# A change to a kernel

A Trainium2 kernel in raw Bass for eight cores. Each change is traced through the code before it is run; then its result is given, and at the end why.

## The inputs

From the reference program:

~~~python
kernel_name = 'mk_sandwich_d1_jaxref_1024_bd904d'
def setup_inputs(seed: int = 0):
    np.random.seed(seed)
    _w = jnp.asarray
    def _L0_attn_setup():
        import jax, jax.numpy as jnp
        import numpy as np
        B, N, E = (2, 2048, 1024)
        H, D = (16, 64)
        BASE = 10000.0
        EPS = 1e-05
        def _lrpe(x, offset=0):
            x = jax.nn.silu(x)
            b, n, h, d = x.shape
            inv_freq = BASE ** (-(jnp.arange(d // 2, dtype=jnp.float32) * 2.0) / d)
            pos = jnp.arange(n, dtype=jnp.float32) + offset
            ang = pos[:, None] * inv_freq[None, :]
            cos = jnp.cos(ang)[None, :, None, :].astype(x.dtype)
            sin = jnp.sin(ang)[None, :, None, :].astype(x.dtype)
            x1, x2 = (x[..., :d // 2], x[..., d // 2:])
            return jnp.concatenate([x1 * cos - x2 * sin, x1 * sin + x2 * cos], axis=-1)
        key = jax.random.key(seed)
        ks = jax.random.split(key, 8)
        std = 0.02
        return {'x': jax.random.normal(ks[0], (B, N, E), dtype=jnp.float32), 'Wq': jax.random.normal(ks[1], (E, E), dtype=jnp.float32) * std, 'Wk': jax.random.normal(ks[2], (E, E), dtype=jnp.float32) * std, 'Wv': jax.random.normal(ks[3], (E, E), dtype=jnp.float32) * std, 'Wo': jax.random.normal(ks[4], (E, E), dtype=jnp.float32) * std, 'Wg1': jax.random.normal(ks[5], (E, D), dtype=jnp.float32) * std, 'Wg2': jax.random.normal(ks[6], (D, E), dtype=jnp.float32) * std, 'gamma': jnp.ones((E,), dtype=jnp.float32), 'beta': jnp.zeros((E,), dtype=jnp.float32)}
    _L0_attn_in = _L0_attn_setup()
    def _L0_ffn_setup():
        import jax, jax.numpy as jnp
        import numpy as np
        B, F, D, H, E, K = (4, 2048, 1024, 2048, 8, 2)
        key = jax.random.key(seed)
        ks = jax.random.split(key, 9)
        sc = lambda k, shape, fan_in: jax.random.normal(k, shape, jnp.float32) * fan_in ** (-0.5)
        return {'x': jax.random.normal(ks[0], (B, F, D), jnp.float32), 'rw1': sc(ks[1], (D, D), D), 'rb1': jnp.zeros((D,), jnp.float32), 'rw2': sc(ks[2], (D, E), D), 'rb2': jnp.zeros((E,), jnp.float32), 'ew1': sc(ks[3], (E, D, H), D), 'eb1': jnp.zeros((E, H), jnp.float32), 'ew2': sc(ks[4], (E, H, D), H), 'eb2': jnp.zeros((E, D), jnp.float32)}
    _L0_ffn_in = _L0_ffn_setup()
    _d = {
        "L0_attn_x": _L0_attn_in["x"],
        "L0_attn_Wq": _L0_attn_in["Wq"],
        "L0_attn_Wk": _L0_attn_in["Wk"],
        "L0_attn_Wv": _L0_attn_in["Wv"],
        "L0_attn_Wo": _L0_attn_in["Wo"],
        "L0_attn_Wg1": _L0_attn_in["Wg1"],
        "L0_attn_Wg2": _L0_attn_in["Wg2"],
        "L0_attn_gamma": _L0_attn_in["gamma"],
        "L0_attn_beta": _L0_attn_in["beta"],
        "L0_ffn_rw1": _L0_ffn_in["rw1"],
        "L0_ffn_rb1": _L0_ffn_in["rb1"],
        "L0_ffn_rw2": _L0_ffn_in["rw2"],
        "L0_ffn_rb2": _L0_ffn_in["rb2"],
        "L0_ffn_ew1": _L0_ffn_in["ew1"],
        "L0_ffn_eb1": _L0_ffn_in["eb1"],
        "L0_ffn_ew2": _L0_ffn_in["ew2"],
        "L0_ffn_eb2": _L0_ffn_in["eb2"],
    }
    _x0 = _d["L0_attn_x"]
    _d["L0_attn_x"] = jax.random.normal(jax.random.fold_in(jax.random.key(seed), 1), (8, 4096, 1024), dtype=_x0.dtype)
    del _x0
    return _d
~~~

## The kernel

This version passes the check below. Parts that the changes do not touch are left out, as marked.

~~~python
import numpy as np
import ml_dtypes
from contextlib import ExitStack
import concourse.bass as bass
import concourse.mybir as mybir
from concourse.bass_utils import run_bass_kernel_spmd
F32 = mybir.dt.float32
BF16 = mybir.dt.bfloat16
U32 = mybir.dt.uint32
AF = mybir.ActivationFunctionType
ALU = mybir.AluOpType
AX = mybir.AxisListType
NB, NTOK, E = 8, 4096, 1024
H, D = 16, 64
C = 128
NCH = NTOK // C
KT = E // 128
NEXP, DH = 8, 2048
KT2 = DH // 128
EPS = 1e-5
RBASE = 10000.0
UNIT = 128
TB = 2 * UNIT
NPAIR, NSINGLE = 32, 7
NBLK = NPAIR + NSINGLE
FIRST1 = 24
NCOL = NBLK + 1
NCAST = 7
NF32 = 12
PIECE = 16
NLATE = 2 * (NEXP - NCAST) * 128 // PIECE
NPAD = TB
NROW = NEXP * NTOK + NBLK * TB
NIT = NCH + 3
GROUPS = [(4 * g, 4) for g in range(7)] + [(28, 3), (31, 1)]
NG = len(GROUPS)
NX = 7
NT = 3
NL = 8
NS = 4
NY = 12
SKIP = 4096
# ... lines 43 to 56 left out
    def __init__(self, eng, sem):
        self.eng, self.sem, self.n = eng, sem, 0
    def done(self, inst):
        inst.then_inc(self.sem, 1)
        self.n += 1
    def wait(self):
        self.eng.wait_ge(self.sem, self.n)
def transpose_order():
    uses = [("ln", 0)]
    for i in range(NIT):
        for kind, c in (("t", i - 3), ("o", i - 2), ("ln", i + 1), ("q", i), ("k", i)):
            if 0 <= c < NCH and (kind, c) != ("ln", 0):
                uses.append((kind, c))
    return {use: n + 1 for n, use in enumerate(uses)}
def group_of(c):
    return next(g for g, (first, n) in enumerate(GROUPS) if first <= c < first + n)
def r1_tiles(i):
    if i < 6:
        return None, ()
    if i >= NCH:
        return 6 + i - NCH, range(4 if i == NCH else 0, KT)
    m = (i - 6) % 4 * 2
    return (i - 6) // 4, (m, m + 1)
def logits_group(i):
    if i > NCH:
        return 6 + i - NCH - 1
    return (i - 10) // 4 if i >= 10 and (i - 10) % 4 == 0 else None
def ranks_group(i):
    return (i - 11) // 4 if i >= 11 and (i - 11) % 4 == 0 and i < NCH else None
def ranks_late(i):
    return 6 + i - NCH - 1 if i > NCH else None
def count(n, buffers):
    return len(range(n, NCH, buffers))
def halves(b):
    return (1,) if FIRST1 <= b < NBLK - 1 and b % 2 == 0 else (0, 1)
def weights_of(b):
    return 1 if b == NBLK - 1 else b % 2
def upto(b):
    return sum(len(halves(n)) for n in range(b))
def nth(b, j):
    return upto(b) + halves(b).index(j) + 1
def pairs_upto(b):
    return sum(len(halves(n)) == 2 for n in range(b))
def user_of(b, j):
    return b - 1 if j in halves(b - 1) else b - 2
def half_no(b, j):
    return nth(b, j) - 1
def sums_before(b, n):
    return len(range(n, upto(b), NS))
def fetches(b):
    return sum(3 if n < NF32 else 1 for n in range(b + 1) if weights_of(n) == weights_of(b))
def same_parity(b):
    return sum(len(halves(n)) for n in range(b % 2, b + 1, 2))
TR = transpose_order()
def build():
    nc = bass.Bass("TRN2", target_bir_lowering=False)
    dt = nc.dram_tensor
    x = dt("x", [NTOK, E], F32, kind="ExternalInput")
    Wq = dt("Wq", [E, E], F32, kind="ExternalInput")
    Wk = dt("Wk", [E, E], F32, kind="ExternalInput")
# ... lines 117 to 121 left out
    beta_fm = dt("beta_fm", [128, KT], F32, kind="ExternalInput")
    rw1 = dt("rw1", [E, E], F32, kind="ExternalInput")
    rb1_fm = dt("rb1_fm", [128, KT], F32, kind="ExternalInput")
    rw2 = dt("rw2", [E, NEXP], F32, kind="ExternalInput")
    rb2_b = dt("rb2_b", [128, NEXP], F32, kind="ExternalInput")
    ew1 = dt("ew1", [NEXP * 128 * 2, KT * DH // 2], F32, kind="ExternalInput")
    eb1_rows = dt("eb1_rows", [NEXP * 128, KT2], F32, kind="ExternalInput")
    ew2 = dt("ew2", [NEXP * 128 * 2, KT2 * E // 2], F32, kind="ExternalInput")
    eb2 = dt("eb2", [NEXP, E], F32, kind="ExternalInput")
    cosr = dt("cosr", [C, NCH * 32], F32, kind="ExternalInput")
    sinr = dt("sinr", [C, NCH * 32], F32, kind="ExternalInput")
    triu_in = dt("triu", [C, C], F32, kind="ExternalInput")
    ltri_in = dt("ltri", [C, C], F32, kind="ExternalInput")
    ident_in = dt("ident", [C, C], F32, kind="ExternalInput")
    out = dt("out", [NTOK, E], F32, kind="ExternalOutput")
    x1s = dt("x1s", [NTOK, E], F32, kind="Internal")
    ts_ = dt("ts", [NTOK + NPAD, E], BF16, kind="Internal")
    ys = dt("ys", [NTOK + NPAD, E], F32, kind="Internal")
    slots = dt("slots", [NROW, 3], F32, kind="Internal")
    w1s = dt("w1s", [NEXP * 128, KT * DH], BF16, kind="Internal")
    w2s = dt("w2s", [NEXP * 128, KT2 * E], BF16, kind="Internal")
    with ExitStack() as ctx:
        def sb(name, shape, d):
            return ctx.enter_context(nc.sbuf_tensor(name, shape, d))
        def ps(name, shape, d):
            return ctx.enter_context(nc.psum_tensor(name, shape, d))
        def sem(name):
            return ctx.enter_context(nc.semaphore(name))
        half = KT * DH
        wA = sb("wA", [128, 2 * half], BF16)
        wB = sb("wB", [128, 2 * half], BF16)
        w1b = [wA[:, 0:half], wB[:, 0:half]]
        w2b = [wA[:, half:2 * half], wB[:, half:2 * half]]
        def square(w, n):
            return w[:, n * KT * E:(n + 1) * KT * E].rearrange("p (k n) -> p k n", k=KT)
        Wq_bf, Wk_bf, Wv_bf, Wo_bf = [square(wA, n) for n in range(4)]
        rw1_bf = square(wB, 0)
        tTb = wB[:, KT * E:KT * E + 2 * KT * 512].rearrange("p (a k t) -> p a k t", a=2, k=KT)
        r1b = wB[:, half:half + KT * 512].rearrange("p (k t) -> p k t", k=KT)
        x6 = wB[:, half + KT * 512:2 * half].bitcast(F32).rearrange("p (a n) -> p a n", a=6)
        x1h = [w.bitcast(F32).rearrange("p (a n) -> p a n", a=8)
               for w in (w1b[0], w2b[0], w1b[1])]
        scr = sb("scr", [128, 34 * 1024], BF16)
        def carver():
            taken = [0]
            def take(n, d=BF16):
                o, m = taken[0], n * (2 if d == F32 else 1)
                taken[0] = o + m
                v = scr[:, o:o + m]
                return v.bitcast(F32) if d == F32 else v
            return take
        take = carver()
        lnb = take(E)
        ln1T = take(KT * C).rearrange("p (k t) -> p k t", k=KT)
        qs, ks, rt = take(E, F32), take(E, F32), take(E, F32)
        qro = take(E)
        kro = [take(E), take(E)]
# ... lines 179 to 188 left out
        cosb, sinb = [angles[:, n * NCH * 32:(n + 1) * NCH * 32].rearrange(
            "p (c d) -> p c d", c=NCH) for n in range(2)]
        xb = [x6[:, n, :] for n in range(6)] + [take(E, F32)]
        Wg1_bf = take(KT * D).rearrange("p (k n) -> p k n", k=KT)
        rtk = take(E, F32)
        room = angles
        used = [0]
        def temp(n, d=F32):
            o = used[0]
            m = n if d == F32 else n // 2
            used[0] = o + m
            return room[:, o:o + m] if d == F32 else room[:, o:o + m].bitcast(d)
        cmp = temp(NEXP * 32, BF16).rearrange("p (x i) -> p x i", x=NEXP)
        nn = temp(2 * NEXP).rearrange("p (a x) -> p a x", a=2)
        Sn = temp(NEXP)
        cum = temp(2 * NEXP).rearrange("p (a x) -> p a x", a=2)
        wgt = temp(2 * NEXP).rearrange("p (a x) -> p a x", a=2)
        m1, qq = temp(1), temp(1)
        G = temp(2 * NCOL * 8, BF16).rearrange("p (a c x) -> p a c x", a=2, x=8)
        Gn = temp(2 * NCOL * 8, BF16).rearrange("p (a c x) -> p a c x", a=2, x=8)
        es = temp(2 * NCOL).rearrange("p (a c) -> p a c", a=2)
        ss = temp(2 * NCOL).rearrange("p (a c) -> p a c", a=2)
        isS, bey, ee, vv, tt, same, wf, raw, skip, wk = [temp(NCOL) for _ in range(10)]
        fS = temp(8)
        take = carver()
        xg = [take(2 * E).rearrange("p (a n) -> p a n", a=2) for _ in range(2)]
        xT = [take(KT * TB).rearrange("p (k t) -> p k t", k=KT) for _ in range(2)]
        hT = take(KT2 * TB).rearrange("p (k t) -> p k t", k=KT2)
        yo = [take(E, F32) for _ in range(2)]
        eb2b = [take(E, F32) for _ in range(2)]
        x1x = take(5 * E, F32).rearrange("p (a n) -> p a n", a=5)
        yo += [take(E, F32) for _ in range(2)]
        take = carver()
        yt = ([take(E, F32) for _ in range(4)] +
              [w2b[1].bitcast(F32)[:, n * E:(n + 1) * E] for n in range(8)])
        x1l = take(3 * E, F32).rearrange("p (a n) -> p a n", a=3)
        def x1_of(c):
            if c < 24:
                return x1h[c // 8][:, c % 8, :], c // 8
            return (x1x[:, c - 24, :], 3) if c < 29 else (x1l[:, c - 29, :], 4)
        def y_of(c):
            return yt[c] if c < NY else x1_of(c - NY)[0]
        Wg2_bf = sb("Wg2_bf", [D, E], BF16)
        g1b = sb("g1b", [D, C], BF16)
        identbf = sb("identbf", [C, C], BF16)
        ltri = sb("ltri_sb", [C, C], BF16)
        ones128 = sb("ones128", [128, 128], BF16)
        trium = sb("trium", [C, C], F32)
        gamma_sb = sb("gamma_sb", [128, KT], F32)
        beta_sb = sb("beta_sb", [128, KT], F32)
        mhalf = sb("mhalf", [128, 1], F32)
        st = sb("st", [128, 4, 2, 6], F32)
        mv = sb("mv", [128, 4, 2], F32)
        ve = sb("ve", [128, 4, 2], F32)
        rs = sb("rs", [128, 4, 2], F32)
        nm3 = sb("nm3", [128, NCH], F32)
        X, O, A, X1 = range(4)
# ... lines 246 to 249 left out
        mx = sb("mx", [128, 4, 8], F32)
        ix = sb("ix", [128, 4, 8], U32)
        ixf = sb("ixf", [128, 4, 2], F32)
        oh = sb("oh", [128, 2, 4, NEXP], F32)
# ... lines 254 to 258 left out
        rf = sb("rf", [128, 4, 2], F32)
        ridx = sb("ridx", [128, NCH, 2], U32)
        dd = sb("dd", [128, 4], F32)
        dth = sb("dth", [128, 4], F32)
        pay = sb("pay", [128, NCH, 2, 3], F32)
        io8 = sb("io8", [128, 4, NEXP], F32)
        base8 = sb("base8", [128, 4, NEXP], F32)
# ... lines 266 to 297 left out
        x1_out = [sem(f"x1_out{n}") for n in range(NX)]
# ... lines 299 to 323 left out
        dd_done, dth_done, pay_done = sem("dd_done"), sem("dth_done"), sem("pay_done")
        m_done, rank_mm, rank_ev = sem("m_done"), sem("rank_mm"), sem("rank_ev")
        ridx_done = sem("ridx_done")
        n_mm, lists_done, table_done = sem("n_mm"), sem("lists_done"), sem("table_done")
        lst_in = [sem(f"lst_in{i}") for i in range(NL)]
        eb1_in = [sem(f"eb1_in{i}") for i in range(4)]
        eb2_in = [sem("eb2_in0"), sem("eb2_in1")]
        xg_in = [sem("xg_in0"), sem("xg_in1")]
        w1_in = [sem("w1_in0"), sem("w1_in1")]
        w2_in = [sem("w2_in0"), sem("w2_in1")]
        w1_pre, w2_pre = sem("w1_pre"), sem("w2_pre")
        xt_mm, xt_ev = sem("xt_mm"), sem("xt_ev")
        h_mm, h_ev = sem("h_mm"), sem("h_ev")
        o_mm, o_ev, base_done = sem("o_mm"), sem("o_ev"), sem("base_done")
        y_add = [sem(f"y_add{n}") for n in range(NS)]
        x1_in = [sem(f"x1_in{n}") for n in range(5)]
        y_in = [sem(f"y_in{n}") for n in range(NY)]
        fmv_done, frs_done = sem("fmv_done"), sem("frs_done")
        yn_done, ob_done = sem("yn_done"), sem("ob_done")
        o_out = [sem(f"o_out{n}") for n in range(NY)]
        def zero_y(e, q):
            rows = NTOK // 16
            e.dma_start(ys[q * rows:(q + 1) * rows, :].rearrange(
                "(p c) (a n) -> p (c a) n", c=2, a=2),
                zero[:, :].unsqueeze(1).to_broadcast([128, 4, E // 2])).then_inc(y_zero, 16)
        def prog_sync(e):
            for c in range(2):
                e.dma_start(xb[c], x[c * C:(c + 1) * C, :]).then_inc(x_in[c], 16)
            e.dma_start(cosb, cosr[:, :].rearrange("p (c d) -> p c d", c=NCH)).then_inc(tab_in, 16)
            e.dma_start(sinb, sinr[:, :].rearrange("p (c d) -> p c d", c=NCH)).then_inc(tab_in, 16)
            e.dma_start(trium[:, :], triu_in[:, :]).then_inc(misc_in, 16)
            e.dma_start(gamma_sb[:, :], gamma_fm[:, :]).then_inc(misc_in, 16)
            e.dma_start(beta_sb[:, :], beta_fm[:, :]).then_inc(misc_in, 16)
            e.dma_start(rb1_sb[:, :], rb1_fm[:, :]).then_inc(misc_in, 16)
            e.dma_start(rb2_sb[:, :], rb2_b[:, :]).then_inc(misc_in, 16)
            e.wait_ge(wv_in, 16)
            for c in range(2, NX):
                e.dma_start(xb[c], x[c * C:(c + 1) * C, :]).then_inc(x_in[c], 16)
            e.wait_ge(g_init, 2)
            sl = slots[:, :].rearrange("(p i) c -> p (i c)", i=256)
# ... lines 364 to 366 left out
            e.wait_ge(v_init, 1)
            for a in range(2):
                e.dma_start(ts_[NTOK + a * 128:NTOK + (a + 1) * 128, :], zero[:, :].bitcast(BF16)
                            ).then_inc(pad_out, 16)
                e.dma_start(ys[NTOK + a * 128:NTOK + (a + 1) * 128, :].rearrange(
                    "p (a n) -> p a n", a=2),
                    zero[:, :].unsqueeze(1).to_broadcast([128, 2, E // 2])).then_inc(pad_out, 16)
            for i in range(NIT):
                c = i - 3
                if c >= 0:
                    e.wait_ge(t_done, c + 1)
                    e.dma_start(ts_[c * C:(c + 1) * C, :], tb[c % NT]).then_inc(t_out[c % NT], 16)
                c = i - 2
                if 0 <= c < NCH:
                    e.wait_ge(x1_done, c + 1)
                    e.dma_start(x1s[c * C:(c + 1) * C, :], xb[c % NX]).then_inc(x1_out[c % NX], 16)
                c = i - 4
                n = c + NX
                if c >= 0 and n < NCH:
                    e.wait_ge(x1_out[c % NX], 16 * (c // NX + 1))
                    e.dma_start(xb[n % NX], x[n * C:(n + 1) * C, :]).then_inc(x_in[n % NX], 16)
                if i >= NIT - 5:
                    for q in range((i - NIT + 5) * 16 // 5, (i - NIT + 6) * 16 // 5):
                        zero_y(e, q)
                if i == NCH:
                    e.wait_ge(cast0_out[0], 16)
                    e.wait_ge(k_mm, NCH)
                    e.dma_start(w1b[0], w1s[0:128, :]).then_inc(w1_pre, 16)
                if i == NIT - 1:
                    e.wait_ge(cast0_out[1], 16)
                    e.wait_ge(v_mm, NCH)
                    e.wait_ge(ao_mm, NCH)
                    e.dma_start(w2b[0], w2s[0:128, :]).then_inc(w2_pre, 16)
            for n in range(NX):
                e.wait_ge(x1_out[n], 16 * count(n, NX))
            x1v = x1s[:, :].rearrange("(c p) n -> p c n", p=C)
            e.wait_ge(h_mm, KT2)
            e.dma_start(x1x, x1v[:, 24:29, :]).then_inc(x1_in[3], 16)
            e.wait_ge(h_mm, KT2 * (NBLK - 2))
            e.dma_start(x1h[0], x1v[:, 0:8, :]).then_inc(x1_in[0], 16)
            e.wait_ge(o_mm, upto(NBLK - 2))
            e.dma_start(x1h[1], x1v[:, 8:16, :]).then_inc(x1_in[1], 16)
            e.wait_ge(h_mm, KT2 * NBLK)
            e.dma_start(x1h[2], x1v[:, 16:24, :]).then_inc(x1_in[2], 16)
            for n in range(NS):
                e.wait_ge(y_add[n], 16 * sums_before(NBLK, n))
            e.wait_ge(o_mm, upto(NBLK))
            for c in range(NY):
                e.dma_start(yt[c], ys[c * C:(c + 1) * C, :]).then_inc(y_in[c], 16)
            e.dma_start(x1l, x1v[:, 29:32, :]).then_inc(x1_in[4], 16)
            for c in range(NY, NCH):
                e.wait_ge(ob_done, c - NY + 1)
                e.dma_start(y_of(c), ys[c * C:(c + 1) * C, :]).then_inc(y_in[c % NY], 16)
        def prog_gpsimd(e):
            def load(dst, src, signal):
                e.dma_start(dst, src[:, :].rearrange("(k p) n -> p k n", p=128)
                            ).then_inc(signal, 16)
            e.dma_start(identbf[:, :], ident_in[:, :]).then_inc(id_in, 16)
            load(Wq_bf, Wq, wq_in)
            load(Wk_bf, Wk, wk_in)
            load(Wv_bf, Wv, wv_in)
            load(Wg1_bf, Wg1, wg_in)
            e.dma_start(Wg2_bf[:, :], Wg2[:, :]).then_inc(wg_in, 16)
            load(Wo_bf, Wo, wo_in)
            load(rw1_bf, rw1, rw_in)
            load(rw2_bf[:, :, :], rw2, rw_in)
            e.dma_start(ltri[:, :], ltri_in[:, :]).then_inc(rw_in, 16)
            step = Steps(e, g_step)
            def rstd(kind, n, eps, nmr):
                e.wait_ge(mv_done[kind], n)
                step.done(e.tensor_scalar(ve[:, kind, 1:2], mv[:, kind, 1:2], eps, None, ALU.add))
                step.done(e.tensor_scalar(ve[:, kind, 0:1], mv[:, kind, 0:1], -1.0, None, ALU.mult))
                step.wait()
                step.done(e.tensor_tensor(rs[:, kind, 0:1], ve[:, kind, 1:2], mhalf[:, :], ALU.pow))
                step.wait()
                e.tensor_tensor(nmr, ve[:, kind, 0:1], rs[:, kind, 0:1], ALU.mult
                                ).then_inc(rs_done[kind], 1)
            step.done(e.memset(mhalf[:, :], -0.5))
            step.wait()
            rstd(X, 1, EPS, rs[:, X, 1:2])
            iu = init.bitcast(U32)
            e.iota(iu[:, :, 0], pattern=[[1, 256]], base=NTOK, channel_multiplier=0
                   ).then_inc(g_init, 1)
            e.memset(init[:, :, 1:3], 0.0).then_inc(g_init, 1)
            pu = pay[:, :, :, :].bitcast(U32)
            for k in range(2):
                e.iota(pu[:, :, k, 0], pattern=[[C, NCH]], base=0, channel_multiplier=1
# ... lines 454 to 457 left out
            for t, pattern, base, mult in (
# ... lines 459 to 473 left out
                e.iota(t, pattern=pattern, base=base, channel_multiplier=mult,
                       allow_small_or_imprecise_dtypes=True).then_inc(g_init, 1)
            e.memset(pay[:, :, 0, 2], 1.0).then_inc(g_init, 1)
            e.memset(pay[:, :, 1, 2], 0.0).then_inc(g_init, 1)
            e.memset(ones128[:, :], 1.0).then_inc(g_init, 1)
            def scatter(c):
                g = group_of(c)
                if c == 0:
                    e.wait_ge(list_out, 32)
                    e.wait_ge(g_init, 21)
                if c == GROUPS[g][0]:
                    e.wait_ge(ridx_done, g + 1)
                    e.wait_ge(pay_done, g + 1)
                for k in range(2):
                    e.indirect_dma_start(
                        slots[:, :], bass.IndirectOffsetOnAxis(ridx[:, c, k:k + 1], 0),
                        pay[:, c, k, :], None).then_inc(slot_out, 16)
            def cast(second, first, last, signal):
                dst, src = ((w1s, ew1), (w2s, ew2))[second]
                e.dma_start(dst[first:last, :],
                            src[:, :].rearrange("(r q) n -> r (q n)", q=2)[first:last, :],
                            max_dma_last_dim=8192).then_inc(signal, 16)
            for i in range(NIT):
# ... lines 497 to 499 left out
                for n in range(2 * NCAST):
                    if n * NCH // (2 * NCAST) == i:
                        m = n // 2 * 128
                        cast(n % 2, m, m + 128, cast_out if n >= 2 else cast0_out[n])
                if 12 <= i < NCH:
                    scatter(i - 12)
# ... lines 506 to 524 left out
                        e.wait_ge(x1_done, c)
                    rstd(A, c + 1, EPS, nm3[:, c:c + 1])
                c = i - 1
                if 0 <= c < NCH:
                    if c > 0:
                        e.wait_ge(oln_done, c)
                    rstd(O, c + 1, 4.0 * EPS, rs[:, O, 1:2])
                c = i - 2
                if 0 <= c < NCH:
                    if c > 0:
                        e.wait_ge(t_done, c)
                    rstd(X1, c + 1, EPS, rs[:, X1, 1:2])
            for c in range(28, NCH):
                scatter(c)
            blocks_gpsimd(e, cast)
            for q in range(NCH // 2):
                e.wait_ge(fmv_done, 2 * (q + 1))
                if q >= 2:
                    e.wait_ge(yn_done, 2 * (q - 1))
                k = slice(q % 2 * 2, q % 2 * 2 + 2)
                step.done(e.tensor_scalar(ve[:, k, 1], mv[:, k, 1], EPS, None, ALU.add))
                step.done(e.tensor_scalar(ve[:, k, 0], mv[:, k, 0], -1.0, None, ALU.mult))
                step.wait()
                step.done(e.tensor_tensor(rs[:, k, 0], ve[:, k, 1],
                                          mhalf[:, :].to_broadcast([128, 2]), ALU.pow))
                step.wait()
                step.done(e.tensor_tensor(ve[:, k, 0], ve[:, k, 0], rs[:, k, 0], ALU.mult))
                step.wait()
                e.tensor_tensor(rs[:, k, 1], ve[:, k, 0], nm3[:, 2 * q:2 * q + 2], ALU.add
                                ).then_inc(frs_done, 1)
        def blocks_gpsimd(e, cast):
            last_row, last_token = e.to_reg(NEXP * 128 - 1), e.to_reg(NTOK + NPAD - 1)
            last_expert = e.to_reg(NEXP - 1)
            def list_in(b):
                if len(halves(b)) == 2:
                    e.indirect_dma_start(
                        lst[b % NL][:, :, :].rearrange("p a c -> p (a c)"), None,
                        slots[:, :].rearrange("(r a) c -> r (a c)", a=2),
                        bass.IndirectOffsetOnAxis(lidx[:, b:b + 1], 0)).then_inc(lst_in[b % NL], 16)
                else:
                    n = (b - FIRST1) // 2
                    e.indirect_dma_start(
                        lst[b % NL][:, 1, :], None, slots[:, :],
                        bass.IndirectOffsetOnAxis(lidx1[:, n:n + 1], 0)).then_inc(lst_in[b % NL], 16)
            def tokens_in(b):
                e.wait_ge(lst_in[b % NL], 16 * (b // NL + 1))
                ids = lst[b % NL][:, :, :].bitcast(U32)
                for j in halves(b):
                    e.indirect_dma_start(
                        xg[b % 2][:, j, :], None, ts_[:, :],
                        bass.IndirectOffsetOnAxis(ids[:, j, 0:1], 0)).then_inc(xg_in[b % 2], 16)
            def bias1_in(b):
                e.indirect_dma_start(
                    eb1b[b % 4][:, :], None, eb1_rows[:, :],
                    bass.IndirectOffsetOnAxis(eidx[:, b:b + 1], 0)).then_inc(eb1_in[b % 4], 16)
            def bias2_in(b):
                e.indirect_dma_start(
                    eb2b[b % 2], None, eb2[:, :],
                    bass.IndirectOffsetOnAxis(bidx[:, b:b + 1], 0),
                    bounds_check=last_expert, oob_is_err=False).then_inc(eb2_in[b % 2], 16)
            last_half, last_cast = e.to_reg(NEXP * 128 * 2 - 1), e.to_reg(NCAST * 128 - 1)
            def weights_in(b, dst, table, signal):
                e.indirect_dma_start(
                    dst[weights_of(b)], None, table[0:NCAST * 128, :] if b < NF32 else table[:, :],
                    bass.IndirectOffsetOnAxis(widx[:, b:b + 1], 0),
                    bounds_check=last_cast if b < NF32 else last_row,
                    oob_is_err=False).then_inc(signal[weights_of(b)], 16)
            def other_in(b, dst, source, signal):
                if b >= NF32:
                    return
                e.wait_ge(signal[weights_of(b)], 16 * (fetches(b) - 2))
                for q in range(2):
                    e.indirect_dma_start(
                        dst[weights_of(b)][:, q * half // 2:(q + 1) * half // 2], None, source[:, :],
                        bass.IndirectOffsetOnAxis(widx32[:, q, b:b + 1], 0),
                        bounds_check=last_half, oob_is_err=False).then_inc(signal[weights_of(b)], 16)
            e.wait_ge(lists_done, 1)
            e.wait_ge(slot_out, 16 * 2 * NCH)
            for b in range(2):
                list_in(b)
            for n in range(NT):
                e.wait_ge(t_out[n], 16 * count(n, NT))
            e.wait_ge(pad_out, 64)
            tokens_in(0)
# ... lines 609 to 624 left out
            for n in range(NX):
                e.wait_ge(x1_out[n], 16 * count(n, NX))
            e.wait_ge(l_mm, NG)
            weights_in(1, w2b, w2s, w2_in)
            bias2_in(1)
            for b in range(NBLK):
                if b + 4 < NBLK:
                    list_in(b + 4)
                if b + 2 < NBLK:
                    if b >= 2:
                        e.wait_ge(h_ev, KT2 * (b - 1))
                    bias1_in(b + 2)
                    e.wait_ge(xt_mm, upto(b + 1))
                    e.wait_ge(base_done, upto(b + 1))
                    tokens_in(b + 2)
                    if b == 0:
                        other_in(1, w1b, ew1, w1_in)
                    other_in(b + 1, w2b, ew2, w2_in)
                    if b + 2 == NF32:
                        e.wait_ge(late_out, 16 * NLATE)
                    e.wait_ge(h_mm, KT2 * (b + 1))
                    if b + 2 < NBLK - 1:
                        weights_in(b + 2, w1b, w1s, w1_in)
                if b == NBLK - 2:
                    e.wait_ge(h_mm, KT2 * (b + 1))
                    weights_in(b + 1, w1b, w1s, w1_in)
                if b > 0:
# ... lines 652 to 657 left out
                for j in halves(b):
                    n = half_no(b, j) % NS
                    e.wait_ge(o_ev, nth(b, j))
                    e.indirect_dma_start(
                        ys[:, :], bass.IndirectOffsetOnAxis(ids[:, j, 0:1], 0), yo[n], None,
                        bounds_check=last_token, compute_op=ALU.add).then_inc(y_add[n], 16)
                if b + 2 < NBLK:
                    other_in(b + 2, w1b, ew1, w1_in)
# ... lines 666 to 674 left out
            def transposes(src, kind, c):
                n = TR[(kind, c)]
                e.wait_ge(tr_ev, n - 1)
                for j in range(KT):
                    t = e.transpose(pT[:, j, :], src[:, j * 128:(j + 1) * 128], identbf[:, :])
                t.then_inc(tr_mm, 1)
            def project(dst, lhs, w, signal):
                for nh in range(2):
                    for k in range(KT):
                        m = e.matmul(dst[:, nh * 512:(nh + 1) * 512], lhs[:, k, :],
                                     w[:, k, nh * 512:(nh + 1) * 512],
                                     start=(k == 0), stop=(k == KT - 1))
                m.then_inc(signal, 1)
            def energies(c, a):
                for j in range(4):
                    tile = 4 * a + j
                    for par in range(2):
                        rows = slice(64 * par, 64 * par + 64)
                        col = par * 512 + j * 128
                        m = e.matmul(pa[:, col:col + 128], kT[rows, tile, :], qT[rows, tile, :],
                                     start=True, stop=True)
                m.then_inc(en_mm, 1)
# ... lines 697 to 857 left out
        def logits(e, g):
            e.wait_ge(l_ev, g)
            for s in range(GROUPS[g][1]):
                for k in range(KT):
                    mm = e.matmul(pl[:, s * NEXP:(s + 1) * NEXP], r1b[:, k, s * C:(s + 1) * C],
                                  rw2_bf[:, k, :], start=(k == 0), stop=(k == KT - 1))
            mm.then_inc(l_mm, 1)
# ... lines 865 to 881 left out
        def blocks_tensor(e):
# ... lines 883 to 885 left out
            for b in range(NBLK):
# ... lines 887 to 891 left out
                e.wait_ge(w1_in[weights_of(b)], 16 * fetches(b))
                e.wait_ge(xt_ev, upto(b + 1))
                if b > 0:
                    e.wait_ge(o_ev, nth(user_of(b, 0), 0))
                cols = slice(halves(b)[0] * C, TB)
                for m in range(KT2):
# ... lines 898 to 900 left out
                    for k in range(KT):
                        mm = e.matmul(ph[m % 4][:, cols],
                                      w1b[weights_of(b)][:, k * DH + m * 128:k * DH + (m + 1) * 128],
                                      xT[b % 2][:, k, cols], start=(k == 0), stop=(k == KT - 1))
                    mm.then_inc(h_mm, 1)
                if b + 1 < NBLK:
                    tokens_t(e, b + 1)
                if b == 0:
                    e.wait_ge(w2_pre, 16)
                e.wait_ge(w2_in[weights_of(b)], 16 * fetches(b))
                e.wait_ge(h_ev, KT2 * (b + 1) - 2)
                for j in halves(b):
                    if b > 0 and j == 1:
                        e.wait_ge(o_ev, upto(b))
                    for nh in range(2):
                        for k in range(KT2):
                            if j == halves(b)[0] and nh == 0 and k == KT2 - 2:
                                e.wait_ge(h_ev, KT2 * (b + 1))
                            mm = e.matmul(po[j][:, nh * 512:(nh + 1) * 512],
                                          hT[:, k, j * C:(j + 1) * C],
                                          w2b[weights_of(b)][:, k * E + nh * 512:k * E + (nh + 1) * 512],
                                          start=(k == 0), stop=(k == KT2 - 1))
                    mm.then_inc(o_mm, 1)
        def tokens_t(e, b):
            e.wait_ge(xg_in[b % 2], 16 * same_parity(b))
            for j in halves(b):
                if b > 0:
                    e.wait_ge(xt_ev, nth(user_of(b, j), j))
                for k in range(KT):
                    t = e.transpose(pt[j][:, k, :], xg[b % 2][:, j, k * 128:(k + 1) * 128],
                                    identbf[:, :])
                t.then_inc(xt_mm, 1)
        def prog_scalar(e):
            def norm(dst, src, kind, n, signal):
                e.wait_ge(rs_done[kind], n)
                e.activation(dst, src, AF.Identity, bias=rs[:, kind, 1:2], scale=rs[:, kind, 0:1]
                             ).then_inc(signal, 1)
            def evict_t(dst, kind, c):
                e.wait_ge(tr_mm, TR[(kind, c)])
                e.copy(dst, pT[:, :, :]).then_inc(tr_ev, 1)
# ... lines 941 to 944 left out
            for i in range(NIT):
# ... lines 946 to 992 left out
                if c < NCH:
                    e.wait_ge(x_in[c % NX], 16 * (c // NX + 1))
                    if i >= 2:
                        e.wait_ge(tr_mm, TR[("o", i - 2)])
# ... lines 997 to 1023 left out
                for m in ms:
                    e.wait_ge(r1_mm, tiles + 1)
                    if m == 0:
                        if g == 0:
                            e.wait_ge(misc_in, 80)
                        e.wait_ge(l_mm, g)
                    bank = pa[:, 512:1024] if m % 2 == 0 else pa[:, 0:512]
                    n = GROUPS[g][1] * C
                    e.activation(r1b[:, m, 0:n], bank[:, 0:n], AF.Silu, bias=rb1_sb[:, m:m + 1]
                                 ).then_inc(r1_ev, 1)
                    tiles += 1
                c = i
                if c < NCH:
                    e.wait_ge(g2_mm, c + 1)
                    e.wait_ge(og_done, c)
                    e.activation(th, pc[:, :], AF.Tanh, scale=0.5).then_inc(th_done, 1)
                    evict_t(kT, "k", c)
            routed_s(e, NG - 1)
            for b in range(NBLK):
                e.wait_ge(eb1_in[b % 4], 16 * (b // 4 + 1))
                if b > 0:
                    e.wait_ge(o_mm, upto(b))
                cols = slice(halves(b)[0] * C, TB)
                for m in range(KT2):
                    e.wait_ge(h_mm, b * KT2 + m + 1)
                    e.activation(hT[:, m, cols], ph[m % 4][:, cols], AF.Silu,
                                 bias=eb1b[b % 4][:, m:m + 1]).then_inc(h_ev, 1)
            for c in range(NCH + 2):
                if c < NCH:
                    y = y_of(c)
                    e.wait_ge(frs_done, c // 2 + 1)
                    e.activation(y, y, AF.Identity, bias=rs[:, c % 4, 1:2], scale=rs[:, c % 4, 0:1]
                                 ).then_inc(yn_done, 1)
                if c >= 2:
                    n = c - 2
                    e.wait_ge(ob_done, n + 1)
                    e.dma_start(out[n * C:(n + 1) * C, :], y_of(n)).then_inc(o_out[n % NY], 16)
            for n in range(NY):
                e.wait_ge(o_out[n], 16 * ((NCH - 1 - n) // NY + 1))
        def routed_s(e, g):
            e.wait_ge(dd_done, g + 1)
            e.wait_ge(pay_done, g)
            n = GROUPS[g][1]
            e.activation(dth[:, 0:n], dd[:, 0:n], AF.Tanh, scale=0.5).then_inc(dth_done, 1)
        def rope(e, step, src, rot, dst, c, signal):
            sv = src.rearrange("p (h a d) -> p h a d", h=H, a=2)
            rv = rot.rearrange("p (h a d) -> p h a d", h=H, a=2)
            dv = dst.rearrange("p (h a d) -> p h a d", h=H, a=2)
            for a in range(2):
                step.done(e.tensor_tensor(
                    rv[:, :, a, :], sv[:, :, 1 - a, :],
                    sinb[:, c, :].unsqueeze(1).to_broadcast([128, H, 32]), ALU.mult))
            s32 = src.rearrange("p (g d) -> p g d", d=32)
            step.wait()
# ... lines 1078 to 1083 left out
        def prog_vector(e):
            step = Steps(e, v_step)
            def then(inst):
                step.done(inst)
                step.wait()
            def stats(src, kind, signal):
                for nh in range(2):
                    step.done(e.bn_stats(st[:, kind, nh, :], src[:, nh * 512:(nh + 1) * 512]))
                step.wait()
                e.bn_aggr(mv[:, kind, :], st[:, kind, :, :].rearrange("p a b -> p (a b)")
                          ).then_inc(signal, 1)
            def masks(c, a):
                e.wait_ge(en_mm, 2 * c + a + 1)
                for par in range(2):
                    e.tensor_tensor(eT[:, a, par, :, :],
                                    pa[:, par * 512:(par + 1) * 512].rearrange(
                                        "p (j t) -> p j t", j=4),
                                    trium[:, :].unsqueeze(1).to_broadcast([128, 4, C]), ALU.mult
                                    ).then_inc(mask_done, 1)
            def logits_ev(g):
                n = GROUPS[g][1]
                e.wait_ge(l_mm, g + 1)
                e.tensor_tensor(lsb[:, 0:n, :], pl[:, 0:n * NEXP].rearrange("p (s x) -> p s x", s=n),
                                rb2_sb[:, :].unsqueeze(1).to_broadcast([128, n, NEXP]), ALU.add
                                ).then_inc(l_ev, 1)
# ... lines 1109 to 1136 left out
            def ranks_ev(g):
                n = GROUPS[g][1]
                e.wait_ge(rank_mm, g + 1)
                e.tensor_tensor(tmp[:, 0:n, :], prk[:, 0:n * NEXP].rearrange("p (s x) -> p s x", s=n),
                                base8[:, 0:n, :], ALU.add).then_inc(rank_ev, 1)
# ... lines 1142 to 1240 left out
            def tokens_ev(b):
                if b >= 2:
                    e.wait_ge(h_mm, KT2 * (b - 1))
                for j in halves(b):
                    e.wait_ge(xt_mm, nth(b, j))
                    e.tensor_copy(xT[b % 2][:, :, j * C:(j + 1) * C], pt[j]).then_inc(xt_ev, 1)
            def blocks():
                for b in range(NBLK):
                    if b == 0:
                        tokens_ev(0)
                    e.wait_ge(lst_in[b % NL], 16 * (b // NL + 1))
                    e.wait_ge(xg_in[b % 2], 16 * same_parity(b))
                    e.wait_ge(eb2_in[b % 2], 16 * (b // 2 + 1))
                    for j in halves(b):
                        h = half_no(b, j)
                        if h >= NS:
                            e.wait_ge(y_add[h % NS], 16 * (h // NS))
                        then(e.tensor_scalar(yo[h % NS], eb2b[b % 2], lst[b % NL][:, j, 1:2], None,
                                             ALU.mult))
                        e.scalar_tensor_tensor(yo[h % NS], xg[b % 2][:, j, :],
                                               lst[b % NL][:, j, 2:3], yo[h % NS],
                                               ALU.mult, ALU.add).then_inc(base_done, 1)
                    if b + 1 < NBLK:
                        tokens_ev(b + 1)
                    for j in halves(b):
                        sums = yo[half_no(b, j) % NS]
                        e.wait_ge(o_mm, nth(b, j))
                        e.wait_ge(base_done, nth(b, j))
                        e.scalar_tensor_tensor(sums, po[j][:, :], lst[b % NL][:, j, 1:2], sums,
                                               ALU.mult, ALU.add).then_inc(o_ev, 1)
# ... lines 1271 to 1277 left out
            for i in range(NIT):
                c = i + 1
                if c < NCH:
                    e.wait_ge(x_in[c % NX], 16 * (c // NX + 1))
                    e.wait_ge(rs_done[X], c)
                    stats(xb[c % NX], X, mv_done[X])
# ... lines 1284 to 1313 left out
                if 0 <= c < NCH:
# ... lines 1315 to 1322 left out
                    e.wait_ge(rs_done[O], c)
                    stats(og, O, mv_done[O])
                c = i - 2
                if 0 <= c < NCH:
                    xc = xb[c % NX]
                    e.wait_ge(rs_done[A], c + 1)
                    e.scalar_tensor_tensor(xc, pb[:, :], rs[:, A, 0:1], xc, ALU.mult, ALU.add
                                           ).then_inc(x1_done, 1)
                    e.wait_ge(x1_done, c + 1)
                    e.wait_ge(rs_done[X1], c)
                    stats(xc, X1, mv_done[X1])
                g = logits_group(i)
                if g is not None and i < NCH:
                    choices(g)
                g = ranks_group(i)
                if g is not None:
                    places(g)
                g = ranks_late(i)
                if g is not None:
                    ranks_ev(g)
                    places(g)
            logits_ev(NG - 1)
            choices(NG - 1)
            ranks_ev(NG - 1)
            places(NG - 1)
            e.wait_ge(rank_mm, NG)
            step.wait()
            e.tensor_tensor(carry[:, :], carry[:, :], Ms[:, :], ALU.add).then_inc(m_done, 1)
            block_table()
            blocks()
            for c in range(NCH + 4):
                if c < NCH:
                    e.wait_ge(y_in[c % NY], 16 * (c // NY + 1))
                    if c >= 4:
                        e.wait_ge(frs_done, c // 2 - 1)
                    stats(y_of(c), c % 4, fmv_done)
                if c >= 4:
                    n = c - 4
                    y = y_of(n)
                    x1c, load = x1_of(n)
                    e.wait_ge(yn_done, n + 1)
                    e.wait_ge(x1_in[load], 16)
                    e.tensor_tensor(y, y, x1c, ALU.add).then_inc(ob_done, 1)
        with nc.Block() as block:
            block.sync(prog_sync)
            block.gpsimd(prog_gpsimd)
            block.vector(prog_vector)
            block.scalar(prog_scalar)
            block.tensor(prog_tensor)
    return nc
_NC_CACHE = None
def _get_nc():
    global _NC_CACHE
    if _NC_CACHE is None:
        _NC_CACHE = build()
    return _NC_CACHE
def kernel(**inputs):
    cos_rep, sin_rep, triu, ident = _host_tables()
# ... lines 1381 to 1384 left out
    base = {
# ... lines 1386 to 1393 left out
        "ew1": by_partition(g["L0_ffn_ew1"]).reshape(NEXP * 128 * 2, -1),
        "eb1_rows": f32(g["L0_ffn_eb1"].reshape(NEXP, KT2, 128).transpose(0, 2, 1)
                        .reshape(NEXP * 128, KT2)),
        "ew2": by_partition(g["L0_ffn_ew2"]).reshape(NEXP * 128 * 2, -1),
        "eb2": g["L0_ffn_eb2"],
# ... lines 1399 to 1413 left out
~~~

## The check

Each version is built for the chip and then run in the instruction-level simulator with its race detector on. The run must end, and the outputs must be finite and agree with the reference within bounds. A version can fail by a data race, a semaphore race, a deadlock, NaN or inf, wrong values, a read of memory that it has not written, or a refusal by the build. The simulator fills memory that was never written with NaN and refuses most reads of bytes that still belong to an earlier tile.

## Change 1, to the kernel above

~~~diff
--- before.py
+++ after.py
@@ -159,8 +159,7 @@
         tTb = wB[:, KT * E:KT * E + 2 * KT * 512].rearrange("p (a k t) -> p a k t", a=2, k=KT)
         r1b = wB[:, half:half + KT * 512].rearrange("p (k t) -> p k t", k=KT)
         x6 = wB[:, half + KT * 512:2 * half].bitcast(F32).rearrange("p (a n) -> p a n", a=6)
-        x1h = [w.bitcast(F32).rearrange("p (a n) -> p a n", a=8)
-               for w in (w1b[0], w2b[0], w1b[1])]
+        yt = [w.bitcast(F32)[:, n * E:(n + 1) * E] for w in (wA, wB) for n in range(16)]
         scr = sb("scr", [128, 34 * 1024], BF16)
         def carver():
             taken = [0]
@@ -216,18 +215,7 @@
         hT = take(KT2 * TB).rearrange("p (k t) -> p k t", k=KT2)
         yo = [take(E, F32) for _ in range(2)]
         eb2b = [take(E, F32) for _ in range(2)]
-        x1x = take(5 * E, F32).rearrange("p (a n) -> p a n", a=5)
         yo += [take(E, F32) for _ in range(2)]
-        take = carver()
-        yt = ([take(E, F32) for _ in range(4)] +
-              [w2b[1].bitcast(F32)[:, n * E:(n + 1) * E] for n in range(8)])
-        x1l = take(3 * E, F32).rearrange("p (a n) -> p a n", a=3)
-        def x1_of(c):
-            if c < 24:
-                return x1h[c // 8][:, c % 8, :], c // 8
-            return (x1x[:, c - 24, :], 3) if c < 29 else (x1l[:, c - 29, :], 4)
-        def y_of(c):
-            return yt[c] if c < NY else x1_of(c - NY)[0]
         Wg2_bf = sb("Wg2_bf", [D, E], BF16)
         g1b = sb("g1b", [D, C], BF16)
         identbf = sb("identbf", [C, C], BF16)
@@ -379,7 +367,7 @@
                 c = i - 2
                 if 0 <= c < NCH:
                     e.wait_ge(x1_done, c + 1)
-                    e.dma_start(x1s[c * C:(c + 1) * C, :], xb[c % NX]).then_inc(x1_out[c % NX], 16)
+                    e.dma_start(out[c * C:(c + 1) * C, :], xb[c % NX]).then_inc(x1_out[c % NX], 16)
                 c = i - 4
                 n = c + NX
                 if c >= 0 and n < NCH:
@@ -397,26 +385,11 @@
                     e.wait_ge(v_mm, NCH)
                     e.wait_ge(ao_mm, NCH)
                     e.dma_start(w2b[0], w2s[0:128, :]).then_inc(w2_pre, 16)
-            for n in range(NX):
-                e.wait_ge(x1_out[n], 16 * count(n, NX))
-            x1v = x1s[:, :].rearrange("(c p) n -> p c n", p=C)
-            e.wait_ge(h_mm, KT2)
-            e.dma_start(x1x, x1v[:, 24:29, :]).then_inc(x1_in[3], 16)
-            e.wait_ge(h_mm, KT2 * (NBLK - 2))
-            e.dma_start(x1h[0], x1v[:, 0:8, :]).then_inc(x1_in[0], 16)
-            e.wait_ge(o_mm, upto(NBLK - 2))
-            e.dma_start(x1h[1], x1v[:, 8:16, :]).then_inc(x1_in[1], 16)
-            e.wait_ge(h_mm, KT2 * NBLK)
-            e.dma_start(x1h[2], x1v[:, 16:24, :]).then_inc(x1_in[2], 16)
             for n in range(NS):
                 e.wait_ge(y_add[n], 16 * sums_before(NBLK, n))
             e.wait_ge(o_mm, upto(NBLK))
-            for c in range(NY):
-                e.dma_start(yt[c], ys[c * C:(c + 1) * C, :]).then_inc(y_in[c], 16)
-            e.dma_start(x1l, x1v[:, 29:32, :]).then_inc(x1_in[4], 16)
-            for c in range(NY, NCH):
-                e.wait_ge(ob_done, c - NY + 1)
-                e.dma_start(y_of(c), ys[c * C:(c + 1) * C, :]).then_inc(y_in[c % NY], 16)
+            for c in range(NCH):
+                e.dma_start(yt[c], ys[c * C:(c + 1) * C, :]).then_inc(y_in[c % NY], 16)
         def prog_gpsimd(e):
             def load(dst, src, signal):
                 e.dma_start(dst, src[:, :].rearrange("(k p) n -> p k n", p=128)
@@ -537,6 +510,13 @@
             for c in range(28, NCH):
                 scatter(c)
             blocks_gpsimd(e, cast)
+            token = pay[:, :, :, :].bitcast(U32)
+            last_out = e.to_reg(NTOK - 1)
+            def add_out(c):
+                e.wait_ge(yn_done, c + 1)
+                e.indirect_dma_start(
+                    out[:, :], bass.IndirectOffsetOnAxis(token[:, c, 0, 0:1], 0), yt[c], None,
+                    bounds_check=last_out, compute_op=ALU.add).then_inc(o_out[c % NY], 16)
             for q in range(NCH // 2):
                 e.wait_ge(fmv_done, 2 * (q + 1))
                 if q >= 2:
@@ -552,6 +532,13 @@
                 step.wait()
                 e.tensor_tensor(rs[:, k, 1], ve[:, k, 0], nm3[:, 2 * q:2 * q + 2], ALU.add
                                 ).then_inc(frs_done, 1)
+                if q >= 2:
+                    add_out(2 * q - 4)
+                    add_out(2 * q - 3)
+            for c in range(NCH - 4, NCH):
+                add_out(c)
+            for n in range(NY):
+                e.wait_ge(o_out[n], 16 * ((NCH - 1 - n) // NY + 1))
         def blocks_gpsimd(e, cast):
             last_row, last_token = e.to_reg(NEXP * 128 - 1), e.to_reg(NTOK + NPAD - 1)
             last_expert = e.to_reg(NEXP - 1)
@@ -1048,18 +1035,10 @@
                     e.wait_ge(h_mm, b * KT2 + m + 1)
                     e.activation(hT[:, m, cols], ph[m % 4][:, cols], AF.Silu,
                                  bias=eb1b[b % 4][:, m:m + 1]).then_inc(h_ev, 1)
-            for c in range(NCH + 2):
-                if c < NCH:
-                    y = y_of(c)
-                    e.wait_ge(frs_done, c // 2 + 1)
-                    e.activation(y, y, AF.Identity, bias=rs[:, c % 4, 1:2], scale=rs[:, c % 4, 0:1]
-                                 ).then_inc(yn_done, 1)
-                if c >= 2:
-                    n = c - 2
-                    e.wait_ge(ob_done, n + 1)
-                    e.dma_start(out[n * C:(n + 1) * C, :], y_of(n)).then_inc(o_out[n % NY], 16)
-            for n in range(NY):
-                e.wait_ge(o_out[n], 16 * ((NCH - 1 - n) // NY + 1))
+            for c in range(NCH):
+                e.wait_ge(frs_done, c // 2 + 1)
+                e.activation(yt[c], yt[c], AF.Identity, bias=rs[:, c % 4, 1:2],
+                             scale=rs[:, c % 4, 0:1]).then_inc(yn_done, 1)
         def routed_s(e, g):
             e.wait_ge(dd_done, g + 1)
             e.wait_ge(pay_done, g)
@@ -1350,19 +1329,11 @@
             e.tensor_tensor(carry[:, :], carry[:, :], Ms[:, :], ALU.add).then_inc(m_done, 1)
             block_table()
             blocks()
-            for c in range(NCH + 4):
-                if c < NCH:
-                    e.wait_ge(y_in[c % NY], 16 * (c // NY + 1))
-                    if c >= 4:
-                        e.wait_ge(frs_done, c // 2 - 1)
-                    stats(y_of(c), c % 4, fmv_done)
+            for c in range(NCH):
+                e.wait_ge(y_in[c % NY], 16 * (c // NY + 1))
                 if c >= 4:
-                    n = c - 4
-                    y = y_of(n)
-                    x1c, load = x1_of(n)
-                    e.wait_ge(yn_done, n + 1)
-                    e.wait_ge(x1_in[load], 16)
-                    e.tensor_tensor(y, y, x1c, ALU.add).then_inc(ob_done, 1)
+                    e.wait_ge(frs_done, c // 2 - 1)
+                stats(yt[c], c % 4, fmv_done)
         with nc.Block() as block:
             block.sync(prog_sync)
             block.gpsimd(prog_gpsimd)
~~~

### Trace

1. The hunks in order.
   - `x1h` goes. `yt` becomes 32 views over `wA` and `wB`.
   - `x1x`, the old `yt`, `x1l`, `x1_of` and `y_of` go. `yo[2]` and `yo[3]` move down in `scr`.
   - The x1 store in `prog_sync` targets `out` instead of `x1s`.
   - The x1 reloads go. All 32 loads of `ys` are issued in one loop on `y_in[c % NY]`, with no `ob_done` wait.
   - `prog_gpsimd` gains `add_out`, an accumulating scatter of `yt[c]` into `out`, plus the final `o_out` waits.
   - `prog_scalar` keeps only the normalising activation.
   - `prog_vector` keeps only `stats`.

2. Shapes of `yt`. `half = KT*DH = 16384`, so `wA` is 32768 bf16 per partition, which is 16384 fp32, or 16 tiles of 1024. Two tensors give 32 disjoint `[128, 1024]` tiles, one per chunk. `w.bitcast(F32)` is applied to the tensor itself, while the visible code mostly slices first. Nothing printed shows that form being refused, so it is only a small risk.

3. Are the weights dead when `yt` is loaded? `prog_sync` first waits `y_add[n] >= 16 * sums_before(NBLK, n)` and `o_mm >= upto(NBLK)`. PE raises the last `o_mm` at block 38, after all its matmuls. It has also waited `w1_in` and `w2_in` at `16 * fetches(b)` for every block, so every weight fetch has landed and been read. The phase-one tenants of `wB` (`rw1_bf`, `x6`, `r1b`, `tTb`) were already displaced by weight fetches, behind waits such as `r1_mm`, `x1_out` and `l_mm`. This overwrite is ordered.

4. Is `ys` final when it is read? Each `y_add[n]` is awaited at its full total, and the DMA page of the Trainium skill says the full increment means the data has landed. Closed.

5. `scr` layout: 4096 (`xg`) + 4096 (`xT`) + 4096 (`hT`) + 4096 (`yo` 0 and 1) + 4096 (`eb2b`) = 20480. So `yo[2]` and `yo[3]` now occupy elements 20480 to 24575, where they formerly sat at 30720 to 34815. The phase-one owners of the new range are partly in left-out lines. Whether the first write of `yo[2]`, at block 1 by VectorE, follows every old reader there cannot be settled from the printed lines.

6. x1 through `out`. The stores go to `out[c*C:(c+1)*C]`. Is each store complete before a read-modify-write of those rows? `blocks_gpsimd` runs `e.wait_ge(x1_out[n], 16 * count(n, NX))` for all seven semaphores before `weights_in(1, w2b, ...)`. `add_out` comes after `blocks_gpsimd` on the same engine. The per-slot `x1_out` waits before reloading `xb` remain. Ordered.

7. The scatter indices. `token[:, c, 0, 0:1]` is the uint32 view of `pay[:, c, 0, 0]`, which the iota with `pattern=[[C, NCH]]`, base 0, multiplier 1 fills with `128c + p`. GpSimd waits `g_init >= 21` in `scatter(0)`, and the printed memsets touch only column 2. Each DMA names 128 distinct rows and different chunks name disjoint rows, so the lost-update hazard of accumulating DMAs does not arise. Issuing the accumulate from GpSimd is what the skill requires.

8. Does the new tail deadlock?
   - q=0 needs `fmv_done` 2, which VectorE supplies from c=0 and 1 without `frs_done`.
   - c=4 needs `frs_done` 1.
   - q=2 needs `yn_done` 2, and ScalarE reaches it after `frs_done` 1. `add_out(0)` and `add_out(1)` then need `yn_done` 1 and 2, already met.
   - q=15 issues chunks 26 and 27, and the last loop issues 28 to 31.

   No cycle appears. Slots `mv[:, c % 4]` and `rs[:, c % 4]` are guarded as before by `frs_done` and `yn_done`. The `ob_done` waiters left with the removed add.

9. `o_out`. Chunks 0, 12 and 24 share `o_out[0]` and may overlap. The only wait is the total: `16 * ((31 - 0)//12 + 1) = 48` for n=0, and `16 * ((31 - 11)//12 + 1) = 32` for n=11. Those equal all increments on each semaphore, so no other mix of increments meets them early.

10. `y_in`, treated the same way. `NY` is still 12 while 32 loads are issued:
    `for c in range(NCH): e.dma_start(yt[c], ys[...]).then_inc(y_in[c % NY], 16)`.
    For slot 0 the loads are c=0, 12 and 24. For slot 7 they are 7, 19 and 31. For slot 11 they are 11 and 23. VectorE waits `y_in[c % NY] >= 16 * (c // NY + 1)`: 16 at c=0, 32 at c=12, 48 at c=24.

    In the old code load 12 followed `ob_done >= 1`, which followed `stats` on chunk 0 and so the wait on `y_in[0] >= 16`. Only one load per semaphore was ever in flight. That wait is gone, and nothing between loads 0 and 12 in `prog_sync` waits on anything.

11. Can the wait at c=0 be met by load 12? The DMA page says HWDGE completion is not FIFO per issuing engine. The 16 engines finish independently, and two DMAs in flight on one semaphore can let an intermediate threshold pass before the first has landed. A value of 16 on `y_in[0]` may be, for example, 15 engine increments of load 0 and one of load 12. Queue order on SP does not help. So `stats(yt[0], ...)` may read a tile not yet fully written, and 32 at c=12 may likewise include increments from load 24. Different increments can meet the same wait, which is a semaphore race. Only the last threshold on each semaphore is a full total.

12. Does another line close it? ScalarE reads `yt[c]` behind `frs_done`, which descends from the same `y_in` wait through `fmv_done`. `add_out` descends from `yn_done`. None carries independent evidence of load c. Other visible users of a shared semaphore either wait for the total (`slot_out`, `o_out`) or order the next DMA behind an earlier wait (`other_in`, `x1_out`). This one does neither.

13. Weighing. The removed `ob_done` wait was what kept `y_in[c % NY]` to one load in flight, and with 32 loads on 12 semaphores the intermediate waits are ambiguous on every schedule. The consequent early read of `yt[c]` is the same fault seen as a data race, but the wait itself is the defect and should be reported first. The `scr` move of step 5 and the bitcast of step 2 are lesser possibilities. The forecast is a semaphore race on `y_in`.

Verdict before the run: it fails with a semaphore race (chance of passing: 7 in 100).

### Result

The version failed with a semaphore race.

~~~text
SemaphoreRace: SP (I-287) increments semaphore 223:y_in0 from 16 to 32 and is not ordered after DVE (I-5834)'s wait for it >= 16, which can be met by SP (I-275) (incremented it to 16) and also by this update: on hardware the wait may pass after either.
~~~

## Trying a fix

Steps 10 and 11 found this: I-5834 is VectorE's wait for 16 on `y_in0`; I-275 and I-287 are the loads of chunks 0 and 12. Each later load must follow the increments already counted on its semaphore; a wait in `prog_sync` supplies that without more semaphores.

~~~diff
--- before.py
+++ after.py
@@ -390,4 +390,6 @@
             e.wait_ge(o_mm, upto(NBLK))
             for c in range(NCH):
+                if c >= NY:
+                    e.wait_ge(y_in[c % NY], 16 * (c // NY))
                 e.dma_start(yt[c], ys[c * C:(c + 1) * C, :]).then_inc(y_in[c % NY], 16)
         def prog_gpsimd(e):
~~~

Load 12 now follows 16 on `y_in[0]`, and load 24 follows 32, so no later increment can stand in for a counted one. The new waits need only loads already issued, hence no deadlock. `o_out` is awaited at totals only. The moved `yo[2]` and `yo[3]` and the detector's view of overlapping accumulates into `out` remain as risks that the first fault may have hidden; the patch should still probably pass. Chance of passing: 80 in 100.

The patched version passed the check.

The run confirms that the order in `prog_sync` is enough for the check; the patched version was not run on a chip. The patch cures the fault: load 12 is issued only after load 0 has raised `y_in[0]` to 16, and load 24 only after 32. It gives up having all 32 loads in flight at once: at most one per semaphore, so 12, remain. `o_out` needs no such wait.

## Why change 1 failed

A later increment on a semaphore is safe for a wait if it is ordered after that wait, or after the increments that the wait counted. Before the change, `e.wait_ge(ob_done, c - NY + 1)` gave the first kind of order; the patch gives the second. The Trainium skill's DMA page has the reason: two DMAs in flight on one semaphore can fill a threshold early. On a chip, partly stale chunks could be read (not run).

The trace in hindsight. The forecast before the first run was right. Steps 10 and 11 decided it, and step 9 correctly separated `o_out`, where only totals of 48 and 32 are awaited.

The `scr` move in step 5 rested on left-out lines; the patched version keeps that layout, and the check accepts it. The patched version also keeps the bitcast of `wA` and `wB` in step 2, the reuse in step 3 and the accumulate into `out` in steps 6 and 7, so the check accepts these too.

To carry over. When a change gives every load its own buffer and drops the reuse wait, check whether that wait also ordered the increments of a shared semaphore: for each threshold, every increment that it does not count must be ordered after the wait, or after the increments that it counts.
